# A change to a kernel

A Trainium2 kernel in raw Bass. Each change is traced through the code before it is run; then its result is given, and at the end why.

## The inputs

From the reference program:

~~~python
kernel_name = 'mk_lm_tower_d1_tok_ids1024_r4_4e2a29'
~~~

The reference program's inputs, by name, type and shape:

~~~text
x: int32 [4, 512]
L0_tok_weight: float32 [256, 50257]
L0_tok_bias: float32 [256]
L0_attn_x_r: float32 [1, 1, 256]
L0_attn_x_w: float32 [1, 1, 256]
L0_attn_x_k: float32 [1, 1, 256]
L0_attn_x_v: float32 [1, 1, 256]
L0_attn_x_a: float32 [1, 1, 256]
L0_attn_x_g: float32 [1, 1, 256]
L0_attn_w0: float32 [1, 1, 256]
L0_attn_w1: float32 [256, 64]
L0_attn_w2: float32 [64, 256]
L0_attn_a0: float32 [1, 1, 256]
L0_attn_a1: float32 [256, 64]
L0_attn_a2: float32 [64, 256]
L0_attn_v0: float32 [1, 1, 256]
L0_attn_v1: float32 [256, 32]
L0_attn_v2: float32 [32, 256]
L0_attn_g1: float32 [256, 128]
L0_attn_g2: float32 [128, 256]
L0_attn_k_k: float32 [1, 1, 256]
L0_attn_k_a: float32 [1, 1, 256]
L0_attn_r_k: float32 [4, 64]
L0_attn_Wr: float32 [256, 256]
L0_attn_Wk: float32 [256, 256]
L0_attn_Wv: float32 [256, 256]
L0_attn_Wo: float32 [256, 256]
L0_attn_ln_w: float32 [256]
L0_attn_ln_b: float32 [256]
L0_ffn_w_red: float32 [256, 16]
L0_ffn_wg: float32 [8, 16]
L0_ffn_W1: float32 [8, 256, 512]
L0_ffn_b1: float32 [8, 512]
L0_ffn_W2: float32 [8, 512, 256]
L0_ffn_b2: float32 [8, 256]
~~~

## The kernel

This version passes the check below. Parts that the changes do not touch are left out, as marked.

~~~python
from contextlib import ExitStack
import concourse.bass as bass
from concourse import mybir
F32 = mybir.dt.float32
U32 = mybir.dt.uint32
ALU = mybir.AluOpType
ACT = mybir.ActivationFunctionType
AX = mybir.AxisListType
B, T, C = 4, 512, 256
H, HS = 4, 64
L = 32
TILES = T // L
CH = 2
SLABS = TILES // CH
BLK = CH * B
NT = BLK * L
UN = 2 * CH * 2
E, HID, G = 8, 512, 16
HC = HID // 128
FT = 4
FN = FT * 128
ROUTE = """wgsq wgmax wginv lg2 topi topf count scan_t more start tiles end base passed start2 place place2 place3 owner owner2 esum""".split()
SORTED = TILES + E
DECAY = -0.6065306597126334
LN_EPS, GN_EPS = 1e-5, 0.00064
LIFT = 20
LN2 = 0.6931471805599453
ORDER = """Q.start P.k Q.X0 O.mean P.r Q.T0 P.v Q.X1 O.var P.lw Q.T1 P.vg P.la Q.X2 O.out P.w P.lg Q.T2 O.add P.a P.g Q.X3 P.norm
Q.T3 Q.W0 P.decay Q.A0 P.key Q.S0 P.ar Q.W1 P.kbd Q.A1 P.bonus P.tok0 P.tok1 P.bbd Q.S1 P.tok2 P.tok3 P.M P.tok4 P.tok5
F.xT Q.yT P.masks F.xx""".split()
AHEAD = {"O": -1, "Q": 0, "P": 1, "F": 2}
VECS = ["x_r", "x_w", "x_k", "x_v", "x_a", "x_g", "w0", "a0", "v0", "k_k", "k_a", "r_k", "ln_w", "ln_b"]
CONSTS = [("ident", 128), ("ones_bd", 128), ("mean_bd", 128), ("strict_bd", 128), ("upto", 2 * L), ("pairs", L),
          ("eye", L), ("low", 4 * L), ("half", 2), ("iota", E),
          ("blocks", 128), ("before", 128), ("tile_rows", TILES), ("tile_no", SORTED)]
def after(step):
    return ROUTE.index(step) + 1
def build(nc, table, tokens, tok_bias, cvec, consts, W, w1, w2, a1, a2, v1, v2, g1, g2, w_red, wg, W1, b1, W2, b2, sorted_x, sorted_o, out):
    ctx = ExitStack()
    with ctx:
        def sem(name):
            return ctx.enter_context(nc.semaphore(name))
        at = [0]
        WORDS = 52000
        arena = ctx.enter_context(nc.sbuf_tensor("arena", [128, WORDS], F32))
        def carve(*dims):
            n = 1
            for d in dims:
                n *= d
            flat = arena[:, at[0]:at[0] + n]
            at[0] += n
            assert at[0] <= WORDS, at[0]
            if len(dims) == 1:
                return flat
            names = "abcdef"[:len(dims)]
            return flat.rearrange(f"p ({' '.join(names)}) -> p {' '.join(names)}",
                                  **{k: d for k, d in zip(names[:-1], dims[:-1])})
        res = carve(TILES, C)
        cst = {}
# ... lines 60 to 75 left out
        w_sb = {k: carve(2, C) for k in "rkvo"}
        w1_sb, a1_sb, v1_sb, g1_sb = carve(2, 64), carve(2, 64), carve(2, 32), carve(2, 128)
        w2_sb, a2_sb, v2_sb, g2_sb = carve(C), carve(C), carve(C), carve(C)
        xT = carve(2, CH + 1, B * L)
        scan_keep = carve(2 * NT)
        mix = [carve(2, NT) for _ in range(3)]
        r, k, v = carve(2, NT), carve(2, NT), carve(2, NT)
        low_v, low_w, low_a, low_g = carve(NT), carve(NT), carve(NT), carve(NT)
        vgate, sig_w, iclr, kk = carve(2, NT), carve(2, NT), carve(2, NT), carve(2, NT)
        inv, v2nd = carve(2, NT), carve(2, NT)
        at_tmp = at[0]
        tmp, tmp2 = carve(2, NT), carve(2, NT)
        at[0] = at_tmp
        xn, xx = carve(CH, C), carve(2, BLK, L)
        invp = carve(2, BLK, L)
        b_bd, k_bd, v_bd = (carve(2, BLK, 2 * L) for _ in range(3))
        prod = [carve(2, BLK, L + 1) for _ in range(2)]
        ar = [carve(2, BLK, 2 * L) for _ in range(2)]
        a_bd = [carve(2, BLK, 2 * L) for _ in range(2)]
        gate, rtv = [carve(2, NT) for _ in range(2)], [carve(2, NT) for _ in range(2)]
        n_bd, mak_bd = [carve(UN, 128) for _ in range(2)], [carve(UN, 128) for _ in range(2)]
        b_tok, k_tok, v_tok = ([carve(UN, 128) for _ in range(2)] for _ in range(3))
        v_cmp, v_e = [carve(UN, HS) for _ in range(2)], [carve(UN, 2 * HS) for _ in range(2)]
        mrb, mrk = ([carve(UN, 2 * L) for _ in range(2)] for _ in range(2))
        u_0 = [carve(UN, L) for _ in range(2)]
        u_bd = carve(UN, 128)
        t_c, u_c, x_c = carve(UN, L), carve(UN, L), carve(UN, L)
        state = carve(2 * B, HS)
        state_bd = carve(2 * B, 128)
        w_s, sa_e, sa_bd = carve(4, HS), carve(4, 128), carve(4, 128)
        yT, yd, ysq = carve(2, NT), carve(2, NT), carve(2, NT)
        yinv = inv
        attn_end = at[0]
        at[0] = shared
        xn2 = carve(TILES, C)
        xT2 = carve(2, TILES * 128)
        red = carve(TILES * 128)
        logits, ex, onehot, picked = carve(TILES, E), carve(TILES, E), carve(TILES, E), carve(TILES, E)
        top, topf = carve(TILES, E), carve(TILES, E)
# ... lines 115 to 139 left out
        ps = ctx.enter_context(nc.psum_tensor("ps", [128, 8, 512], F32))
# ... lines 141 to 155 left out
        def unit(p, c, b):
            return (p * CH + c) * 2 + b // 2
        UPDATES = ["Q.start", "Q.T0", "Q.T1", "Q.T2", "Q.T3"]
        def pipeline(engine, emit):
            def partly(turn):
                for step in ORDER:
                    slab = turn + AHEAD[step[0]]
                    if 0 <= slab < SLABS:
                        emit(step, slab, slab % 2)
            for turn in (-2, -1, 0):
                partly(turn)
            with engine.Fori(0, SLABS // 2 - 2) as j:
                for turn in (1, 2):
                    for step in ORDER:
                        ahead = turn + AHEAD[step[0]]
                        emit(step, 2 * j + ahead, ahead % 2)
            for turn in range(SLABS - 3, SLABS + 1):
                partly(turn)
        @block.sync
        def _(sp):
# ... lines 176 to 188 left out
            for dst, src, rows in ((w2_sb, w2, 64), (a2_sb, a2, 64), (v2_sb, v2, 32), (g2_sb, g2, 128)):
                sp.dma_start(dst[0:rows, :], src[:, :]).then_inc(s["weights_in"], 16)
            sp.wait_ge(s["slab_ok"], SLABS + 1)
            sp.dma_start(wred_sb, w_red[:, :, :]).then_inc(s["ffn_in"], 16)
            sp.dma_start(wg_sb[0:E, :], wg[:, :]).then_inc(s["ffn_in"], 16)
            sp.dma_start(b2_sb[0:E, :], b2[:, :]).then_inc(s["ffn_in"], 16)
            for e in range(E):
                sp.dma_start(W1_sb[:, e * 2 * HID:(e + 1) * 2 * HID], W1[e]).then_inc(s["wexp_in"], 16)
                sp.dma_start(W2_sb[:, e * HC * C:(e + 1) * HC * C], W2[e]).then_inc(s["wexp_in"], 16)
            sp.dma_start(b1_sb, b1[:, :]).then_inc(s["wexp_in"], 16)
# ... lines 199 to 219 left out
        def _(pool):
            pool.dma_start(ids, tokens[:, :]).then_inc(s["ids_in"], 16)
            pool.wait_ge(s["ids_in"], 16)
            for t in range(TILES):
                pool.indirect_dma_start(out=res[:, t, :], out_offset=None, in_=table[:, :],
                                        in_offset=bass.IndirectOffsetOnAxis(ap=ids[:, t:t + 1], axis=0)
                                        ).then_inc(s["rows_in"], 16)
            def emit(step, i, par):
                n = i + 1
                if step == "P.v":
                    pool.wait_ge(s["v_ok"], n)
                    if not (isinstance(i, int) and i == 0):
                        pool.wait_ge(s["vbd_ok"], i)
                        pool.wait_ge(s["rtv_ok"], i)
                        pool.wait_ge(s["ubd2_ok"], 5 * i - 3)
                    nc.gpsimd.tensor_tensor(v2nd, v, v, ALU.subtract).then_inc(s["vd_ok"], 1)
                elif step == "P.vg":
                    pool.wait_ge(s["vd_ok"], n)
                    if not (isinstance(i, int) and i == 0):
                        pool.wait_ge(s["ubd2_ok"], 5 * i - 2)
                    pool.wait_ge(s["vg_ok"], n)
                    nc.gpsimd.tensor_tensor(v2nd, v2nd, vgate, ALU.mult).then_inc(s["vs_ok"], 1)
                    pool.wait_ge(s["vs_ok"], n)
                    nc.gpsimd.tensor_tensor(v2nd, v2nd, v, ALU.add).then_inc(s["v2_ok"], 1)
                elif step in ("Q.start", "Q.T0", "Q.T1", "Q.T2", "Q.T3"):
                    lvl = UPDATES.index(step)
                    last_slab = isinstance(i, int) and i == SLABS - 1
                    if lvl == 0:
                        pool.wait_ge(s["v2_ok"], n)
                    elif lvl == 2 and not last_slab:
                        pool.wait_ge(s["vd_ok"], n + 1)
                    elif lvl == 3 and not last_slab:
                        pool.wait_ge(s["v2_ok"], n + 1)
                    if lvl:
                        pool.wait_ge(s["u_ok"], 4 * i + lvl)
                    else:
                        pool.wait_ge(s["u0_ok"], n)
                    low = slice(64, 128)
                    nc.gpsimd.tensor_tensor(u_bd[low, :, 64:128].rearrange("p u (q t) -> p u q t", q=2),
                                            (u_c if lvl else u_0[par])[low].unsqueeze(2).broadcast_to([64, UN, 2, L]),
                                            cst["blocks"][low, 64:128].rearrange("p (q t) -> p q t", q=2).unsqueeze(1)
                                            .broadcast_to([64, UN, 2, L]), ALU.mult).then_inc(s["ubd2_ok"], 1)
            pool.wait_ge(s["zeroed"], 1)
            pool.wait_ge(s["consts_in"], 16 * (len(CONSTS) + 2))
            pipeline(pool, emit)
            pool.wait_ge(s["ubd2_ok"], 5 * SLABS)
            pool.wait_ge(s["cleared"], 16)
            pool.wait_ge(s["place_u"], 1)
# ... lines 268 to 278 left out
        def _(act):
# ... lines 280 to 283 left out
            def copy2(dst, bank, ready, done, n):
                act.wait_ge(s[ready], n)
                nc.scalar.copy(dst, ps[:, bank, :].rearrange("p (a t) -> p a t", a=2)).then_inc(s[done], 1)
            def sigmoid2(dst, bank, bias, ready, done, n):
                act.wait_ge(s[ready], n)
                for p in range(2):
                    last = nc.scalar.activation(dst[:, p, :], ps[:, bank, p * NT:(p + 1) * NT], ACT.Sigmoid, bias=vec[bias][:, p:p + 1])
                last.then_inc(s[done], 1)
            def halves(dst, src, done):
                for h in range(2):
                    q = slice(64 * h, 64 * h + 64)
                    last = nc.scalar.copy(dst[q, :, :, L * h:L * h + L], src[q])
                last.then_inc(s[done], 1)
            def emit(step, i, par):
# ... lines 298 to 307 left out
                elif step == "P.v":
                    copy2(v, 3, "v_ps", "v_ok", n)
                    act.wait_ge(s["lv_ps"], n)
                    nc.scalar.copy(low_v[0:32, :], ps[0:32, 0, 0:NT]).then_inc(s["lv_ok"], 1)
                elif step == "P.lw":
                    nc.scalar.preload_act_table_set("sigmoid_and_others")
# ... lines 314 to 317 left out
                elif step == "P.la":
                    act.wait_ge(s["la_ps"], n)
                    nc.scalar.copy(low_a[0:64, :], ps[0:64, 3, 0:NT]).then_inc(s["la_ok"], 1)
                elif step == "P.w":
                    sigmoid2(sig_w, 0, "w0", "w_ps", "w_ok", n)
                elif step == "P.lg":
                    act.wait_ge(s["lg_ps"], n)
                    nc.scalar.activation(low_g, ps[:, 1, 0:NT], ACT.Sigmoid).then_inc(s["lg_ok"], 1)
                elif step == "P.a":
                    sigmoid2(iclr, 2, "a0", "a_ps", "a_ok", n)
                elif step == "P.g":
                    if not (isinstance(i, int) and i == 0):
                        act.wait_ge(s["z_ok"], i)
                    copy2(gate[par], 3, "g_ps", "g_ok", n)
                elif step == "P.decay":
# ... lines 333 to 335 left out
                    nc.scalar.activation(prod[par][:, :, :, 1:L + 1], logs, ACT.Exp, scale=DECAY).then_inc(s["prod_ok"], 1)
                    nc.scalar.activation(invp, logs, ACT.Exp, scale=-DECAY).then_inc(s["invp_ok"], 1)
                    act.wait_ge(s["nmax_ok"], n)
                    nc.scalar.activation(inv, inv, ACT.Ln, scale=float(2 ** LIFT)).then_inc(s["lnk_ok"], 1)
                    act.wait_ge(s["lnk_ok"], n)
                    nc.scalar.activation(inv, inv, ACT.Exp, scale=-0.5, bias=lift).then_inc(s["nrm_ok"], 1)
                elif step == "P.key":
                    act.wait_ge(s["v2_ok"], n)
                    halves(v_bd, v2nd.rearrange("p a (b t) -> p a b t", b=BLK), "vbd_ok")
                elif step == "P.ar":
                    act.wait_ge(s["ar_ok"], n)
                    halves(a_bd[par], ar[par][:, :, :, 0:L], "abd_ok")
                elif step[:5] == "P.tok":
                    j = int(step[5])
                    act.wait_ge(s["tok_ps"], 6 * i + j + 1)
                    nc.scalar.copy((k_tok, b_tok, v_tok)[j // 2][par][:, 4 * (j % 2):4 * (j % 2) + 4, :],
                                   ps[:, j % 2, :].rearrange("p (u t) -> p u t", u=4)).then_inc(s["tok_ok"], 1)
                elif step in UPDATES:
                    lvl = UPDATES.index(step)
                    if lvl:
                        act.wait_ge(s["u_ok"], 4 * i + lvl)
                    else:
                        act.wait_ge(s["u0_ok"], n)
                    for q in (0, 1):
                        rows = slice(32 * q, 32 * q + 32)
                        last = nc.scalar.copy(u_bd[rows, :, L * q:L * q + L], (u_c if lvl else u_0[par])[rows])
                    last.then_inc(s["ubd_ok"], 1)
                elif step[:3] == "Q.W":
                    act.wait_ge(s["w_ps_c"], 2 * i + int(step[3]) + 1)
                    nc.scalar.copy(w_s, ps[:, 4, 0:256].rearrange("p (u t) -> p u t", u=4)).then_inc(s["w_ok_c"], 1)
                elif step[:3] == "Q.A":
                    act.wait_ge(s["sa_ok"], 2 * i + int(step[3]) + 1)
                    for h in range(2):
                        last = nc.scalar.activation(sa_bd[:, :, HS * h:HS * h + HS], ps[:, 5, 0:256].rearrange("p (u t) -> p u t", u=4),
# ... lines 370 to 376 left out
                        q = slice(64 * h, 64 * h + 64)
                        last = nc.scalar.copy(state_bd[q, :, HS * h:HS * h + HS], state[q])
                    last.then_inc(s["sbd_ok"], 1)
                elif step == "Q.yT":
                    nc.scalar.copy(yT.rearrange("p a (c x) -> p c a x", c=CH),
                                   ps[:, 7, :].rearrange("p (c a x) -> p c a x", c=CH, a=2)).then_inc(s["yT_ok"], 1)
                elif step == "P.masks":
                    act.wait_ge(s["vcmp_ok"], n)
                    for e in range(2):
                        q = slice(64 * e, 64 * e + 64)
                        last = nc.scalar.copy(v_e[par][q, :, HS * e:HS * e + HS], v_cmp[par][q])
                    last.then_inc(s["ve_ok"], 1)
                elif step == "O.var":
# ... lines 390 to 398 left out
            for t in range(0, TILES, FT):
                act.wait_ge(s["xT2_ps"], t // FT + 1)
                nc.scalar.copy(xT2[:, :, t * 128:(t + FT) * 128], ps[:, 0:2, :]).then_inc(s["xT2_ok"], 1)
            for t in range(TILES // FT):
                act.wait_ge(s["red_ps"], t + 1)
                nc.scalar.copy(red[0:G, t * FN:(t + 1) * FN], ps[0:G, 2 + t % 2, :]).then_inc(s["red_ok"], 1)
            act.wait_ge(s["dif_ok"], 1)
            nc.scalar.activation(ex, ex, ACT.Exp).then_inc(s["exp_ok"], 1)
            def copy_x(q, b):
                act.wait_ge(s["xsT_ps"], q + 1)
                if not isinstance(q, int) or q >= 2:
                    act.wait_ge(s["h_ps"], q - 1 if isinstance(q, int) else q + 0 - 1)
                nc.scalar.copy(x_sT[b], ps[:, b, 0:256].rearrange("p (a t) -> p a t", a=2)).then_inc(s["xsT_ok"], 1)
            def gelu_h(q, b):
                act.wait_ge(s["pre_ok"], q + 1)
                nc.scalar.activation(h_act[b], h_pre[b], ACT.Gelu).then_inc(s["act_ok"], 1)
            def copy_h(q, b):
                act.wait_ge(s["hT_ps"], q + 1)
                nc.scalar.copy(hT[b], ps[:, 4 + b, :].rearrange("p (a t) -> p a t", a=HC)).then_inc(s["hT_ok"], 1)
            copy_x(0, 0)
            gelu_h(0, 0)
# ... lines 420 to 430 left out
        def _(dve):
            V = nc.vector
# ... lines 433 to 450 left out
            for t in range(TILES):
                V.tensor_tensor(res[:, t, :], res[:, t, :], bias_rows, ALU.add).then_inc(s["biased"], 1)
            for t in range(TILES):
                dve.wait_ge(s["biased"], t + 1)
# ... lines 455 to 461 left out
            dve.wait_ge(s["rstd1_ok"], 1)
            def per_unit(mask):
                return mask.unsqueeze(1).broadcast_to([128, UN, L])
            def blocks(x):
                return x.rearrange("p a (b t) -> p a b t", b=BLK)
            def two(bank):
                return ps[:, bank, :].rearrange("p (a t) -> p a t", a=2)
            def mixed(i, j, name):
                if j >= 3:
                    dve.wait_ge(s[("k_ps", "r_ps", "lv_ps")[j - 3]], i + 1)
                for p in range(2):
                    last = V.scalar_tensor_tensor(out=mix[j % 3][:, p, :], in0=xx[:, p].rearrange("p b t -> p (b t)"),
                                                  scalar=vec[name][:, p:p + 1],
                                                  in1=xT[:, p, 1:CH + 1, :].rearrange("p c t -> p (c t)"),
                                                  op0=ALU.mult, op1=ALU.add)
                last.then_inc(s["mix_ok"], 1)
            def spread(dst, x, done):
                for h in range(2):
                    q = slice(64 * h, 64 * h + 64)
                    last = V.tensor_tensor(dst[q, :, :, L * h:L * h + L], blocks(x[q]), invp[q], ALU.mult)
                last.then_inc(s[done], 1)
            def emit(step, i, par):
                n = i + 1
                if step == "F.xT":
                    for c in range(CH):
                        t = i * CH + c
                        last = V.tensor_scalar(xn[:, c, :], res[:, t, :], moments[:, t, 0:1], rstd[:, bass.ds(t, 1)],
                                               ALU.subtract, ALU.mult)
                    last.then_inc(s["xn_ok"], 1)
                elif step == "F.xx":
                    dve.wait_ge(s["xT_ok"], n)
                    xb = xT.rearrange("p a c (b t) -> p a (c b) t", t=L)
                    V.tensor_tensor(xx[:, :, :, 1:L], xb[:, :, B:B + BLK, 0:L - 1], xb[:, :, B:B + BLK, 1:L], ALU.subtract)
                    V.tensor_tensor(xx[:, :, :, 0:1], xb[:, :, 0:BLK, L - 1:L], xb[:, :, B:B + BLK, 0:1],
                                    ALU.subtract).then_inc(s["xx_ok"], 1)
                    dve.wait_ge(s["xx_ok"], n)
                    mixed(i, 0, "x_k")
                    mixed(i, 1, "x_r")
# ... lines 500 to 515 left out
                elif step == "P.g":
                    dve.wait_ge(s["w_ok"], n)
                    V.tensor_tensor_scan(tmp2.rearrange("p a t -> p (a t)"), scan_keep, sig_w.rearrange("p a t -> p (a t)"), 0.0,
                                         ALU.mult, ALU.add).then_inc(s["scan_ok"], 1)
                elif step == "P.norm":
                    dve.wait_ge(s["nrm_ps"], n)
                    V.tensor_scalar(inv, two(0), 1e-24, None, ALU.max).then_inc(s["nmax_ok"], 1)
                elif step == "P.key":
                    dve.wait_ge(s["a_ok"], n)
# ... lines 525 to 528 left out
                    dve.wait_ge(s["t1_ok"], n)
                    V.scalar_tensor_tensor(out=k, in0=tmp2, scalar=1.0, in1=k, op0=ALU.add, op1=ALU.mult).then_inc(s["k2_ok"], 1)
                    dve.wait_ge(s["k2_ok"], n)
                    dve.wait_ge(s["r_ok"], n)
# ... lines 533 to 538 left out
                elif step == "P.ar":
                    dve.wait_ge(s["kkn_ok"], n)
                    V.tensor_tensor(ar[par][:, :, :, 0:L], blocks(kk), prod[par][:, :, :, 0:L], ALU.mult)
                    V.tensor_tensor(ar[par][:, :, :, L:2 * L], blocks(r), prod[par][:, :, :, 1:L + 1],
                                    ALU.mult).then_inc(s["ar_ok"], 1)
                    V.scalar_tensor_tensor(out=tmp2, in0=kk, scalar=-1.0, in1=iclr, op0=ALU.mult, op1=ALU.mult).then_inc(s["bn_ok"], 1)
                elif step == "P.kbd":
                    spread(k_bd, k, "kbd_ok")
# ... lines 547 to 553 left out
                elif step == "P.masks":
                    dve.wait_ge(s["m_ps"], n)
                    m1 = ps[:, 2, :].rearrange("p (u x) -> p u x", x=2 * L)
                    m2 = ps[:, 3, :].rearrange("p (u x) -> p u x", x=2 * L)
                    V.tensor_tensor(u_0[par], m1[:, :, 0:L], per_unit(cst["pairs"]), ALU.mult).then_inc(s["pairs_ok"], 1)
                    strict = cst["strict_bd"].rearrange("p (q t) -> p q t", q=4).unsqueeze(1).broadcast_to([128, UN, 4, L])
                    for dst, src in ((n_bd[par], m1), (mak_bd[par], m2)):
                        V.tensor_tensor(dst.rearrange("p u (q t) -> p u q t", q=4),
                                        src[:, :, 0:L].unsqueeze(2).broadcast_to([128, UN, 4, L]), strict, ALU.mult)
                    upto = cst["upto"].rearrange("p (e t) -> p e t", e=2).unsqueeze(1).broadcast_to([128, UN, 2, L])
                    for dst, src in ((mrb[par], m1), (mrk[par], m2)):
                        last = V.tensor_tensor(dst.rearrange("p u (e t) -> p u e t", e=2),
                                               src[:, :, L:2 * L].unsqueeze(2).broadcast_to([128, UN, 2, L]), upto, ALU.mult)
                    last.then_inc(s["masks_ok"], 1)
                    dve.wait_ge(s["pairs_ok"], n)
                    V.tensor_tensor(u_0[par], u_0[par], per_unit(cst["eye"]), ALU.add).then_inc(s["u0_ok"], 1)
                elif step == "P.tok5":
                    dve.wait_ge(s["tok_ok"], 6 * n)
                    V.tensor_tensor(v_cmp[par], v_tok[par][:, :, 0:HS], v_tok[par][:, :, HS:2 * HS], ALU.add).then_inc(s["vcmp_ok"], 1)
                elif step == "Q.start":
                    dve.wait_ge(s["u0_ok"], n)
                    V.transpose(t_c.rearrange("p u t -> p (u t)"), u_0[par].rearrange("p u t -> p (u t)")).then_inc(s["t_ok"], 1)
                elif step[:3] == "Q.X":
                    lvl = int(step[3])
                    dve.wait_ge(s["x_ps"], 4 * i + lvl + 1)
                    V.tensor_tensor(x_c, ps[:, 4, 0:UN * L].rearrange("p (u t) -> p u t", u=UN),
                                    per_unit(cst["low"][:, L * lvl:L * lvl + L]), ALU.mult).then_inc(s["x_ok"], 1)
                elif step[:3] == "Q.T":
                    lvl = int(step[3])
                    dve.wait_ge(s["t_ps"], 4 * i + lvl + 1)
                    V.tensor_tensor(t_c, ps[:, 5, 0:UN * L].rearrange("p (u t) -> p u t", u=UN), t_c, ALU.add).then_inc(s["t_ok"], 1)
                    dve.wait_ge(s["t_ok"], 5 * i + lvl + 2)
                    dve.wait_ge(s["ubd_ok"], 5 * i + lvl + 1)
                    dve.wait_ge(s["ubd2_ok"], 5 * i + lvl + 1)
                    V.transpose(u_c.rearrange("p u t -> p (u t)"), t_c.rearrange("p u t -> p (u t)")).then_inc(s["u_ok"], 1)
                elif step[:3] == "Q.A":
                    dve.wait_ge(s["sa_ps"], 2 * i + int(step[3]) + 1)
                    for e in range(2):
                        q = slice(64 * e, 64 * e + 64)
                        last = V.tensor_copy(sa_e[q, :, HS * e:HS * e + HS], ps[q, 5, 0:256].rearrange("p (u t) -> p u t", u=4))
                    last.then_inc(s["sa_ok"], 1)
                elif step[:3] == "Q.S":
                    c = int(step[3])
                    dve.wait_ge(s["s_ps"], 2 * i + c + 1)
                    V.tensor_tensor(state.rearrange("p u t -> p (u t)"), ps[:, 6, :], state.rearrange("p u t -> p (u t)"),
                                    ALU.add).then_inc(s["s_sum"], 1)
                    dve.wait_ge(s["s_sum"], 2 * i + c + 1)
                    whole = prod[par].rearrange("p a (c b) t -> p a c b t", c=CH)[:, :, c, :, L:L + 1].broadcast_to([128, 2, B, HS])
                    last = V.tensor_tensor(state.rearrange("p (a b) t -> p a b t", a=2), state.rearrange("p (a b) t -> p a b t", a=2),
                                           whole, ALU.mult)
                    last.then_inc(s["s_ok"], 1)
                elif step == "O.mean":
                    dve.wait_ge(s["mean_ps"], n)
                    V.tensor_tensor(yd, yT, two(6), ALU.subtract).then_inc(s["yd_ok"], 1)
                    dve.wait_ge(s["yd_ok"], n)
                    V.tensor_tensor(ysq, yd, yd, ALU.mult).then_inc(s["ysq_ok"], 1)
                elif step == "O.out":
                    dve.wait_ge(s["ysd_ok"], n)
                    V.tensor_tensor(yd, yd, yinv, ALU.mult).then_inc(s["yz1"], 1)
                    dve.wait_ge(s["yz1"], n)
                    for p in range(2):
                        last = V.tensor_scalar(yd[:, p, :], yd[:, p, :], vec["ln_w"][:, p:p + 1], vec["ln_b"][:, p:p + 1],
                                               ALU.mult, ALU.add)
                    last.then_inc(s["yz2"], 1)
                    dve.wait_ge(s["yz2"], n)
                    V.tensor_tensor(yd, yd, rtv[par], ALU.add).then_inc(s["yz3"], 1)
                    dve.wait_ge(s["yz3"], n)
                    V.tensor_tensor(ysq, yd, gate[par], ALU.mult).then_inc(s["z_ok"], 1)
                elif step == "O.add":
                    dve.wait_ge(s["o_ps"], n)
                    rows = res[:, bass.ds(i * CH, CH), :].rearrange("p t c -> p (t c)")
                    V.tensor_tensor(rows, ps[:, 6, :], rows, ALU.add).then_inc(s["slab_ok"], 1)
            pipeline(dve, emit)
            dve.wait_ge(s["slab_ok"], SLABS + 1)
            V.memset(ones_sb, 1.0)
            V.memset(keep_e, 1.0).then_inc(s["ffn_set"], 1)
# ... lines 630 to 720 left out
            def pre(q, b):
                e = dve.value_load(owner[0:1, bass.ds(q, 1)], min_val=0, max_val=E - 1)
                dve.wait_ge(s["h_ps"], q + 1)
                V.tensor_tensor(h_pre[b], ps[:, 2 + b, :], b1_sb[:, bass.ds(e * HID, HID)], ALU.add).then_inc(s["pre_ok"], 1)
            def result(q, b):
                dve.wait_ge(s["o2_ps"], q + 1)
                if not isinstance(q, int) or q >= 2:
                    dve.wait_ge(s[f"o_out{b}"], 16 * (q // 2) if isinstance(q, int) else (q - b) * 8)
                V.tensor_copy(o_s[b], ps[:, 6 + b, 0:C]).then_inc(s["o2_ok"], 1)
# ... lines 730 to 744 left out
            for t in range(TILES):
                dve.wait_ge(s[f"back_in{t // FT}"], 16 * FT)
                V.scalar_tensor_tensor(out=res[:, t, :], in0=back[:, t, :], scalar=score[:, t:t + 1], in1=res[:, t, :],
                                       op0=ALU.mult, op1=ALU.add).then_inc(s["final_ok"], 1)
        @block.tensor
        def _(pe):
# ... lines 751 to 753 left out
            pe.wait_ge(s["zeroed"], 1)
            def full(w, src, bank):
                for m in range(2):
                    for kt in range(2):
                        last = mm(ps[:, bank, m * NT:(m + 1) * NT], w[:, kt, m * 128:(m + 1) * 128], src[:, kt, :],
                                  start=kt == 0, stop=kt == 1)
                return last
            def down(w, src, bank, rows):
                for kt in range(2):
                    last = mm(ps[0:rows, bank, 0:NT], w[:, kt, :], src[:, kt, :], start=kt == 0, stop=kt == 1)
                return last
            def up(w, src, bank, rows):
                for m in range(2):
                    last = mm(ps[:, bank, m * NT:(m + 1) * NT], w[0:rows, m * 128:(m + 1) * 128], src[0:rows, :], start=True, stop=True)
                return last
            def over_heads(w, src, bank):
                for p in range(2):
                    last = mm(ps[:, bank, p * NT:(p + 1) * NT], w, src[:, p, :], start=True, stop=True)
                return last
            def emit(step, i, par):
                n = i + 1
                if step == "F.xT":
                    pe.wait_ge(s["xn_ok"], n)
                    if not (isinstance(i, int) and i == 0):
                        pe.wait_ge(s["tok_ok"], 6 * i)
                    for p in range(2):
                        for c in range(CH):
                            last = nc.tensor.transpose(ps[:, 0, p * NT + c * 128:p * NT + (c + 1) * 128],
                                                       xn[:, c, p * 128:(p + 1) * 128], ident)
                    last.then_inc(s["xT_ps"], 1)
                elif step == "P.k":
                    pe.wait_ge(s["mix_ok"], 6 * i + 1)
                    full(w_sb["k"], mix[0], 1).then_inc(s["k_ps"], 1)
                elif step == "P.r":
                    pe.wait_ge(s["mix_ok"], 6 * i + 2)
                    if not (isinstance(i, int) and i == 0):
                        pe.wait_ge(s["masks_ok"], i)
                    full(w_sb["r"], mix[1], 2).then_inc(s["r_ps"], 1)
                elif step == "P.v":
                    pe.wait_ge(s["mix_ok"], 6 * i + 3)
                    full(w_sb["v"], mix[2], 3).then_inc(s["v_ps"], 1)
                    pe.wait_ge(s["xT_ok"], n)
                    down(v1_sb, mix[2], 0, 32).then_inc(s["lv_ps"], 1)
                elif step == "P.lw":
                    pe.wait_ge(s["mix_ok"], 6 * i + 4)
                    pe.wait_ge(s["k_ok"], n)
                    down(w1_sb, mix[0], 1, 64).then_inc(s["lw_ps"], 1)
# ... lines 801 to 818 left out
                elif step == "P.g":
                    pe.wait_ge(s["lg_ok"], n)
                    up(g2_sb, low_g, 3, 128).then_inc(s["g_ps"], 1)
                elif step == "P.norm":
                    pe.wait_ge(s["sq_ok"], n)
                    pe.wait_ge(s["w_ok"], n)
                    over_heads(cst["ones_bd"], tmp, 0).then_inc(s["nrm_ps"], 1)
                elif step == "P.ar":
                    pe.wait_ge(s["rkr_ok"], n)
                    over_heads(cst["ones_bd"], tmp, 1).then_inc(s["rt_ps"], 1)
                elif step == "P.M":
                    pe.wait_ge(s["bbd_ok"], n)
                    pe.wait_ge(s["a_ok"], n)
                    pe.wait_ge(s["g_ok"], n)
                    for src, bank in ((b_bd, 2), (k_bd, 3)):
                        for p in range(2):
                            for u in range(BLK):
                                q, col = 64 * (u % 2), ((p * BLK + u) // 2) * 2 * L
                                last = mm(ps[q:q + 64, bank, col:col + 2 * L], src[:, p, u, :], ar[par][:, p, u, :],
                                          start=True, stop=True)
                    last.then_inc(s["m_ps"], 1)
                elif step[:5] == "P.tok":
                    j = int(step[5])
                    if j == 0:
                        pe.wait_ge(s["kbd_ok"], n)
                        pe.wait_ge(s["nmax_ok"], n)
                    elif j == 1:
                        pe.wait_ge(s["rtv_ok"], n)
                    else:
                        pe.wait_ge(s["tok_ok"], 6 * i + j - 1)
                        if j == 2:
                            pe.wait_ge(s["bbd_ok"], n)
                        if j == 4:
                            pe.wait_ge(s["vbd_ok"], n)
                    for w in range(4):
                        last = nc.tensor.transpose(ps[:, j % 2, w * 128:(w + 1) * 128],
                                                   (k_bd, b_bd, v_bd)[j // 2][:, j % 2, 2 * w:2 * w + 2, :].rearrange("p a b -> p (a b)"),
                                                   ident)
                    last.then_inc(s["tok_ps"], 1)
                elif step[:3] == "Q.X":
                    lvl = int(step[3])
                    if lvl == 0:
                        pe.wait_ge(s["masks_ok"], n)
                    pe.wait_ge(s["t_ok"], 5 * i + lvl + 1)
                    for u in range(UN):
                        last = mm(ps[:, 4, u * L:(u + 1) * L], n_bd[par][:, u, :], t_c[:, u, :], start=True, stop=True)
                    last.then_inc(s["x_ps"], 1)
                elif step[:3] == "Q.T":
                    lvl = int(step[3])
# ... lines 868 to 872 left out
                    last.then_inc(s["t_ps"], 1)
                elif step[:3] == "Q.W":
                    c = int(step[3])
                    if c:
                        pe.wait_ge(s["s_ok"], 2 * i + c)
                    else:
                        pe.wait_ge(s["vcmp_ok"], n)
                        pe.wait_ge(s["ve_ok"], n)
                        pe.wait_ge(s["abd_ok"], n)
                    for k in range(4):
                        mm(ps[:, 4, k * HS:(k + 1) * HS], mak_bd[par][:, unit(k // 2, c, 2 * (k % 2)), :],
                           v_cmp[par][:, unit(k // 2, c, 2 * (k % 2)), :], start=k == 0, stop=False, skip_group_check=True)
                    for k in range(4):
# ... lines 886 to 922 left out
                elif step == "O.mean":
                    pe.wait_ge(s["yT_ok"], n)
                    pe.wait_ge(s["s_ok"], 2 * n)
                    over_heads(cst["mean_bd"], yT, 6).then_inc(s["mean_ps"], 1)
                elif step == "O.var":
                    pe.wait_ge(s["ysq_ok"], n)
                    over_heads(cst["mean_bd"], ysq, 7).then_inc(s["var_ps"], 1)
                elif step == "O.out":
                    pe.wait_ge(s["z_ok"], n + 1)
                    for c in range(CH):
                        for p in range(2):
                            last = mm(ps[:, 6, c * C:(c + 1) * C], ysq[:, p, c * 128:(c + 1) * 128], w_sb["o"][:, p, :],
                                      start=p == 0, stop=p == 1)
                    last.then_inc(s["o_ps"], 1)
            pipeline(pe, emit)
            pe.wait_ge(s["slab_ok"], SLABS + 1)
            for t in range(0, TILES, FT):
                pe.wait_ge(s["xn2_ok"], t + FT)
                if t:
# ... lines 942 to 963 left out
            mm(ps[:, 4, 0:128], cst["before"], onehot.rearrange("p t e -> p (t e)"), start=True, stop=True)
            mm(ps[:, 4, 128:256], ones_sb, onehot.rearrange("p t e -> p (t e)"), start=True, stop=True).then_inc(s["tot_ps"], 1)
            pe.wait_ge(s["route"], after("place"))
            pe.wait_ge(s["picked_ok"], 1)
# ... lines 968 to 980 left out
            def up_x(q, b):
                pe.wait_ge(s[f"xs_in{b}"], 16 * (q // 2 + 1) if isinstance(q, int) else (q - b) * 8 + 16)
                if not isinstance(q, int) or q >= 2:
                    pe.wait_ge(s["xsT_ok"], q - 1)
                for p in range(2):
                    last = nc.tensor.transpose(ps[:, b, p * 128:(p + 1) * 128], x_s[b][:, p * 128:(p + 1) * 128], ident)
                last.then_inc(s["xsT_ps"], 1)
            def up_h(q, b):
                e = pe.value_load(owner[0:1, bass.ds(q, 1)], min_val=0, max_val=E - 1)
                pe.wait_ge(s["xsT_ok"], q + 1)
                if not isinstance(q, int) or q >= 2:
                    pe.wait_ge(s["pre_ok"], q - 1)
                for p in range(2):
                    last = mm(ps[:, 2 + b, :], x_sT[b][:, p, :], W1_sb[:, bass.ds(e * (2 * HID) + p * HID, HID)], start=p == 0, stop=p == 1)
                last.then_inc(s["h_ps"], 1)
            def turn_h(q, b):
                pe.wait_ge(s["act_ok"], q + 1)
                if not isinstance(q, int) or q >= 2:
                    pe.wait_ge(s["hT_ok"], q - 1)
                for m in range(HC):
                    last = nc.tensor.transpose(ps[:, 4 + b, m * 128:(m + 1) * 128], h_act[b][:, m * 128:(m + 1) * 128], ident)
                last.then_inc(s["hT_ps"], 1)
            def down_h(q, b):
                e = pe.value_load(owner[0:1, bass.ds(q, 1)], min_val=0, max_val=E - 1)
                pe.wait_ge(s["hT_ok"], q + 1)
                if not isinstance(q, int) or q >= 2:
                    pe.wait_ge(s["o2_ok"], q - 1)
                for m in range(HC):
                    last = mm(ps[:, 6 + b, 0:C], hT[b][:, m, :], W2_sb[:, bass.ds(e * (HC * C) + m * C, C)], start=m == 0, stop=m == HC - 1)
                last.then_inc(s["o2_ps"], 1)
# ... lines 1011 to 1026 left out
def kernel(**inputs):
# ... lines 1028 to 1031 left out
    P = "L0_attn_"
    def two(w):
        return np.ascontiguousarray(w.reshape(2, 128, -1).transpose(1, 0, 2))
# ... lines 1035 to 1073 left out
    args = [nc.dram_tensor(name, value.shape, mybir.dt.from_np(value.dtype), kind="ExternalInput").ap()
            for name, value in arrays.items()]
    args += [nc.dram_tensor(name, (SORTED * 128, C), F32, kind="Internal").ap() for name in ("sorted_x", "sorted_o")]
    args.append(nc.dram_tensor("out", (TILES, 128, C), F32, kind="ExternalOutput").ap())
# ... lines 1078 to 1081 left out
~~~

## The check

Each version is built for the chip and then run in the instruction-level simulator with its race detector on. The run must end, and the outputs must be finite and agree with the reference within bounds. A version can fail by a data race, a semaphore race, a deadlock, NaN or inf, wrong values, a read of memory that it has not written, or a refusal by the build. The simulator fills memory that was never written with NaN and refuses most reads of bytes that still belong to an earlier tile.

## Change 1, to the kernel above

~~~diff
--- before.py
+++ after.py
@@ -25,9 +25,9 @@
 LN_EPS, GN_EPS = 1e-5, 0.00064
 LIFT = 20
 LN2 = 0.6931471805599453
-ORDER = """Q.start P.k Q.X0 O.mean P.r Q.T0 P.v Q.X1 O.var P.lw Q.T1 P.vg P.la Q.X2 O.out P.w P.lg Q.T2 O.add P.a P.g Q.X3 P.norm
-Q.T3 Q.W0 P.decay Q.A0 P.key Q.S0 P.ar Q.W1 P.kbd Q.A1 P.bonus P.tok0 P.tok1 P.bbd Q.S1 P.tok2 P.tok3 P.M P.tok4 P.tok5
-F.xT Q.yT P.masks F.xx""".split()
+ORDER = """Q.start P.k O.mean P.r Q.X0 P.v Q.T0 P.vd O.var P.lw Q.X1 P.vg Q.T1 P.vgate O.z1 P.la P.w Q.X2 O.z2 P.lg P.a Q.T2
+P.vbd F.xn P.g O.out0 Q.X3 P.norm Q.T3 Q.W0 F.xT P.decay O.out1 O.add Q.A0 P.tok0 P.tok1 P.key Q.S0 P.vcmp P.ar Q.W1 P.rt P.kbd
+Q.A1 P.bonus P.tok2 P.tok3 P.bbd Q.S1 P.tok4 P.tok5 P.M F.xx P.ve Q.yT P.masks""".split()
 AHEAD = {"O": -1, "Q": 0, "P": 1, "F": 2}
 VECS = ["x_r", "x_w", "x_k", "x_v", "x_a", "x_g", "w0", "a0", "v0", "k_k", "k_a", "r_k", "ln_w", "ln_b"]
 CONSTS = [("ident", 128), ("ones_bd", 128), ("mean_bd", 128), ("strict_bd", 128), ("upto", 2 * L), ("pairs", L),
@@ -83,10 +83,8 @@
         low_v, low_w, low_a, low_g = carve(NT), carve(NT), carve(NT), carve(NT)
         vgate, sig_w, iclr, kk = carve(2, NT), carve(2, NT), carve(2, NT), carve(2, NT)
         inv, v2nd = carve(2, NT), carve(2, NT)
-        at_tmp = at[0]
         tmp, tmp2 = carve(2, NT), carve(2, NT)
-        at[0] = at_tmp
-        xn, xx = carve(CH, C), carve(2, BLK, L)
+        xx = tmp2.rearrange("p a (b t) -> p a b t", b=BLK)
         invp = carve(2, BLK, L)
         b_bd, k_bd, v_bd = (carve(2, BLK, 2 * L) for _ in range(3))
         prod = [carve(2, BLK, L + 1) for _ in range(2)]
@@ -105,6 +103,7 @@
         w_s, sa_e, sa_bd = carve(4, HS), carve(4, 128), carve(4, 128)
         yT, yd, ysq = carve(2, NT), carve(2, NT), carve(2, NT)
         yinv = inv
+        xn = yd.rearrange("p a (c t) -> p (a c t)", c=CH).rearrange("p (c x) -> p c x", c=CH)
         attn_end = at[0]
         at[0] = shared
         xn2 = carve(TILES, C)
@@ -226,14 +225,14 @@
                                         ).then_inc(s["rows_in"], 16)
             def emit(step, i, par):
                 n = i + 1
-                if step == "P.v":
+                if step == "P.vd":
                     pool.wait_ge(s["v_ok"], n)
                     if not (isinstance(i, int) and i == 0):
                         pool.wait_ge(s["vbd_ok"], i)
                         pool.wait_ge(s["rtv_ok"], i)
                         pool.wait_ge(s["ubd2_ok"], 5 * i - 3)
                     nc.gpsimd.tensor_tensor(v2nd, v, v, ALU.subtract).then_inc(s["vd_ok"], 1)
-                elif step == "P.vg":
+                elif step == "P.vgate":
                     pool.wait_ge(s["vd_ok"], n)
                     if not (isinstance(i, int) and i == 0):
                         pool.wait_ge(s["ubd2_ok"], 5 * i - 2)
@@ -339,7 +338,7 @@
                     nc.scalar.activation(inv, inv, ACT.Ln, scale=float(2 ** LIFT)).then_inc(s["lnk_ok"], 1)
                     act.wait_ge(s["lnk_ok"], n)
                     nc.scalar.activation(inv, inv, ACT.Exp, scale=-0.5, bias=lift).then_inc(s["nrm_ok"], 1)
-                elif step == "P.key":
+                elif step == "P.vbd":
                     act.wait_ge(s["v2_ok"], n)
                     halves(v_bd, v2nd.rearrange("p a (b t) -> p a b t", b=BLK), "vbd_ok")
                 elif step == "P.ar":
@@ -348,7 +347,7 @@
                 elif step[:5] == "P.tok":
                     j = int(step[5])
                     act.wait_ge(s["tok_ps"], 6 * i + j + 1)
-                    nc.scalar.copy((k_tok, b_tok, v_tok)[j // 2][par][:, 4 * (j % 2):4 * (j % 2) + 4, :],
+                    nc.scalar.copy((v_tok, k_tok, b_tok)[j // 2][par][:, 4 * (j % 2):4 * (j % 2) + 4, :],
                                    ps[:, j % 2, :].rearrange("p (u t) -> p u t", u=4)).then_inc(s["tok_ok"], 1)
                 elif step in UPDATES:
                     lvl = UPDATES.index(step)
@@ -380,7 +379,7 @@
                 elif step == "Q.yT":
                     nc.scalar.copy(yT.rearrange("p a (c x) -> p c a x", c=CH),
                                    ps[:, 7, :].rearrange("p (c a x) -> p c a x", c=CH, a=2)).then_inc(s["yT_ok"], 1)
-                elif step == "P.masks":
+                elif step == "P.ve":
                     act.wait_ge(s["vcmp_ok"], n)
                     for e in range(2):
                         q = slice(64 * e, 64 * e + 64)
@@ -482,7 +481,7 @@
                 last.then_inc(s[done], 1)
             def emit(step, i, par):
                 n = i + 1
-                if step == "F.xT":
+                if step == "F.xn":
                     for c in range(CH):
                         t = i * CH + c
                         last = V.tensor_scalar(xn[:, c, :], res[:, t, :], moments[:, t, 0:1], rstd[:, bass.ds(t, 1)],
@@ -557,18 +556,18 @@
                     m2 = ps[:, 3, :].rearrange("p (u x) -> p u x", x=2 * L)
                     V.tensor_tensor(u_0[par], m1[:, :, 0:L], per_unit(cst["pairs"]), ALU.mult).then_inc(s["pairs_ok"], 1)
                     strict = cst["strict_bd"].rearrange("p (q t) -> p q t", q=4).unsqueeze(1).broadcast_to([128, UN, 4, L])
-                    for dst, src in ((n_bd[par], m1), (mak_bd[par], m2)):
-                        V.tensor_tensor(dst.rearrange("p u (q t) -> p u q t", q=4),
+                    upto = cst["upto"].rearrange("p (e t) -> p e t", e=2).unsqueeze(1).broadcast_to([128, UN, 2, L])
+                    for own, other, src in ((n_bd[par], mrb[par], m1), (mak_bd[par], mrk[par], m2)):
+                        V.tensor_tensor(own.rearrange("p u (q t) -> p u q t", q=4),
                                         src[:, :, 0:L].unsqueeze(2).broadcast_to([128, UN, 4, L]), strict, ALU.mult)
-                    upto = cst["upto"].rearrange("p (e t) -> p e t", e=2).unsqueeze(1).broadcast_to([128, UN, 2, L])
-                    for dst, src in ((mrb[par], m1), (mrk[par], m2)):
-                        last = V.tensor_tensor(dst.rearrange("p u (e t) -> p u e t", e=2),
-                                               src[:, :, L:2 * L].unsqueeze(2).broadcast_to([128, UN, 2, L]), upto, ALU.mult)
-                    last.then_inc(s["masks_ok"], 1)
-                    dve.wait_ge(s["pairs_ok"], n)
-                    V.tensor_tensor(u_0[par], u_0[par], per_unit(cst["eye"]), ALU.add).then_inc(s["u0_ok"], 1)
-                elif step == "P.tok5":
-                    dve.wait_ge(s["tok_ok"], 6 * n)
+                        V.tensor_tensor(other.rearrange("p u (e t) -> p u e t", e=2),
+                                        src[:, :, L:2 * L].unsqueeze(2).broadcast_to([128, UN, 2, L]), upto,
+                                        ALU.mult).then_inc(s["masks_ok"], 1)
+                        if src is m1:
+                            dve.wait_ge(s["pairs_ok"], n)
+                            V.tensor_tensor(u_0[par], u_0[par], per_unit(cst["eye"]), ALU.add).then_inc(s["u0_ok"], 1)
+                elif step == "P.vcmp":
+                    dve.wait_ge(s["tok_ok"], 6 * i + 2)
                     V.tensor_tensor(v_cmp[par], v_tok[par][:, :, 0:HS], v_tok[par][:, :, HS:2 * HS], ALU.add).then_inc(s["vcmp_ok"], 1)
                 elif step == "Q.start":
                     dve.wait_ge(s["u0_ok"], n)
@@ -607,7 +606,7 @@
                     V.tensor_tensor(yd, yT, two(6), ALU.subtract).then_inc(s["yd_ok"], 1)
                     dve.wait_ge(s["yd_ok"], n)
                     V.tensor_tensor(ysq, yd, yd, ALU.mult).then_inc(s["ysq_ok"], 1)
-                elif step == "O.out":
+                elif step == "O.z1":
                     dve.wait_ge(s["ysd_ok"], n)
                     V.tensor_tensor(yd, yd, yinv, ALU.mult).then_inc(s["yz1"], 1)
                     dve.wait_ge(s["yz1"], n)
@@ -615,12 +614,13 @@
                         last = V.tensor_scalar(yd[:, p, :], yd[:, p, :], vec["ln_w"][:, p:p + 1], vec["ln_b"][:, p:p + 1],
                                                ALU.mult, ALU.add)
                     last.then_inc(s["yz2"], 1)
+                elif step == "O.z2":
                     dve.wait_ge(s["yz2"], n)
                     V.tensor_tensor(yd, yd, rtv[par], ALU.add).then_inc(s["yz3"], 1)
                     dve.wait_ge(s["yz3"], n)
                     V.tensor_tensor(ysq, yd, gate[par], ALU.mult).then_inc(s["z_ok"], 1)
                 elif step == "O.add":
-                    dve.wait_ge(s["o_ps"], n)
+                    dve.wait_ge(s["o_ps"], 2 * n)
                     rows = res[:, bass.ds(i * CH, CH), :].rearrange("p t c -> p (t c)")
                     V.tensor_tensor(rows, ps[:, 6, :], rows, ALU.add).then_inc(s["slab_ok"], 1)
             pipeline(dve, emit)
@@ -775,7 +775,7 @@
                 if step == "F.xT":
                     pe.wait_ge(s["xn_ok"], n)
                     if not (isinstance(i, int) and i == 0):
-                        pe.wait_ge(s["tok_ok"], 6 * i)
+                        pe.wait_ge(s["nmax_ok"], i)
                     for p in range(2):
                         for c in range(CH):
                             last = nc.tensor.transpose(ps[:, 0, p * NT + c * 128:p * NT + (c + 1) * 128],
@@ -783,14 +783,18 @@
                     last.then_inc(s["xT_ps"], 1)
                 elif step == "P.k":
                     pe.wait_ge(s["mix_ok"], 6 * i + 1)
+                    if not (isinstance(i, int) and i == 0):
+                        pe.wait_ge(s["tok_ok"], 6 * i)
                     full(w_sb["k"], mix[0], 1).then_inc(s["k_ps"], 1)
                 elif step == "P.r":
                     pe.wait_ge(s["mix_ok"], 6 * i + 2)
                     if not (isinstance(i, int) and i == 0):
-                        pe.wait_ge(s["masks_ok"], i)
+                        pe.wait_ge(s["masks_ok"], 2 * i - 1)
                     full(w_sb["r"], mix[1], 2).then_inc(s["r_ps"], 1)
                 elif step == "P.v":
                     pe.wait_ge(s["mix_ok"], 6 * i + 3)
+                    if not (isinstance(i, int) and i == 0):
+                        pe.wait_ge(s["masks_ok"], 2 * i)
                     full(w_sb["v"], mix[2], 3).then_inc(s["v_ps"], 1)
                     pe.wait_ge(s["xT_ok"], n)
                     down(v1_sb, mix[2], 0, 32).then_inc(s["lv_ps"], 1)
@@ -823,8 +827,9 @@
                     pe.wait_ge(s["sq_ok"], n)
                     pe.wait_ge(s["w_ok"], n)
                     over_heads(cst["ones_bd"], tmp, 0).then_inc(s["nrm_ps"], 1)
-                elif step == "P.ar":
+                elif step == "P.rt":
                     pe.wait_ge(s["rkr_ok"], n)
+                    pe.wait_ge(s["tok_ok"], 6 * i + 2)
                     over_heads(cst["ones_bd"], tmp, 1).then_inc(s["rt_ps"], 1)
                 elif step == "P.M":
                     pe.wait_ge(s["bbd_ok"], n)
@@ -840,25 +845,28 @@
                 elif step[:5] == "P.tok":
                     j = int(step[5])
                     if j == 0:
-                        pe.wait_ge(s["kbd_ok"], n)
+                        pe.wait_ge(s["vbd_ok"], n)
                         pe.wait_ge(s["nmax_ok"], n)
+                        pe.wait_ge(s["xT_ok"], min(n + 1, SLABS) if isinstance(n, int) else n + 1)
                     elif j == 1:
+                        pe.wait_ge(s["lg_ok"], n)
+                    elif j == 3:
                         pe.wait_ge(s["rtv_ok"], n)
                     else:
                         pe.wait_ge(s["tok_ok"], 6 * i + j - 1)
                         if j == 2:
+                            pe.wait_ge(s["kbd_ok"], n)
+                        if j == 4:
                             pe.wait_ge(s["bbd_ok"], n)
-                        if j == 4:
-                            pe.wait_ge(s["vbd_ok"], n)
                     for w in range(4):
                         last = nc.tensor.transpose(ps[:, j % 2, w * 128:(w + 1) * 128],
-                                                   (k_bd, b_bd, v_bd)[j // 2][:, j % 2, 2 * w:2 * w + 2, :].rearrange("p a b -> p (a b)"),
+                                                   (v_bd, k_bd, b_bd)[j // 2][:, j % 2, 2 * w:2 * w + 2, :].rearrange("p a b -> p (a b)"),
                                                    ident)
                     last.then_inc(s["tok_ps"], 1)
                 elif step[:3] == "Q.X":
                     lvl = int(step[3])
                     if lvl == 0:
-                        pe.wait_ge(s["masks_ok"], n)
+                        pe.wait_ge(s["masks_ok"], 2 * i + 1)
                     pe.wait_ge(s["t_ok"], 5 * i + lvl + 1)
                     for u in range(UN):
                         last = mm(ps[:, 4, u * L:(u + 1) * L], n_bd[par][:, u, :], t_c[:, u, :], start=True, stop=True)
@@ -876,6 +884,7 @@
                     if c:
                         pe.wait_ge(s["s_ok"], 2 * i + c)
                     else:
+                        pe.wait_ge(s["masks_ok"], 2 * n)
                         pe.wait_ge(s["vcmp_ok"], n)
                         pe.wait_ge(s["ve_ok"], n)
                         pe.wait_ge(s["abd_ok"], n)
@@ -927,12 +936,13 @@
                 elif step == "O.var":
                     pe.wait_ge(s["ysq_ok"], n)
                     over_heads(cst["mean_bd"], ysq, 7).then_inc(s["var_ps"], 1)
-                elif step == "O.out":
-                    pe.wait_ge(s["z_ok"], n + 1)
-                    for c in range(CH):
-                        for p in range(2):
-                            last = mm(ps[:, 6, c * C:(c + 1) * C], ysq[:, p, c * 128:(c + 1) * 128], w_sb["o"][:, p, :],
-                                      start=p == 0, stop=p == 1)
+                elif step[:5] == "O.out":
+                    c = int(step[5])
+                    if c == 0:
+                        pe.wait_ge(s["z_ok"], n + 1)
+                    for p in range(2):
+                        last = mm(ps[:, 6, c * C:(c + 1) * C], ysq[:, p, c * 128:(c + 1) * 128], w_sb["o"][:, p, :],
+                                  start=p == 0, stop=p == 1)
                     last.then_inc(s["o_ps"], 1)
             pipeline(pe, emit)
             pe.wait_ge(s["slab_ok"], SLABS + 1)
~~~

### Trace

1. Hunks in order.
- ORDER is rewritten: new names P.vd, P.vgate, P.vbd, P.vcmp, P.ve, P.rt, F.xn, O.z1, O.z2, O.out0, O.out1. F.xT and F.xx move earlier.
- Space: tmp and tmp2 keep their words; xx becomes a view of tmp2, xn a view of yd.
- Pool: P.v becomes P.vd, P.vg becomes P.vgate. ACT: v_bd is filled at P.vbd; tokens come in order v, k, b; v_e is filled at P.ve.
- DVE: xn at F.xn; masks_ok now rises twice a slab; v_cmp waits `6 * i + 2`; O.out splits; O.add waits `2 * n`.
- PE: F.xT waits nmax_ok; P.k, P.r, P.v get waits; rt moves to P.rt; P.tok waits change; Q.X0 and Q.W0 waits change; O.out runs in two halves on bank 6.

2. Space and views. The old xn took CH*C = 512 words and xx 2*8*32 = 512, laid over tmp and tmp2 of 512 each. The total does not move, and xx sat on tmp2 before as well. yd is 2*256 = 512 contiguous words, split as 2 x 256 for xn. The shapes fit.

3. Does xn collide with yd? In a turn DVE runs O.mean, O.z1, O.z2 for slab turn-1, then F.xn for slab turn+2. The last yd read is `V.tensor_tensor(ysq, yd, gate[par], ALU.mult)`, ahead of F.xn on the same strict-FIFO queue. PE reads xn at F.xT. The next yd write is O.mean of the next turn, after `dve.wait_ge(s["mean_ps"], n)`. That matmul follows the F.xT transposes on PE, and the Trainium skill's TensorE page says matmuls complete in program order. In turns -2 to 0, where O is absent, F.xx has waited xT_ok before the next F.xn. xn is safe.

4. Does xx overwrite tmp2 too early? The scan writes tmp2 at P.g, and tmp2 is rewritten at P.key and P.ar. The P.bbd lines are left out, but P.bbd precedes F.xx in ORDER. From F.xx on, mixed reads xx until the next P.g. PE waits mix_ok for the printed P steps ahead of that. Nothing printed uses tmp2 in P.ve, Q.yT or P.masks.

5. xT has a single copy; is it overwritten while mixed still reads it? The ACT lines for F.xT are left out. The transposes need xn_ok from F.xn, after P.lg and P.a in ORDER. The P.lg lines on PE are left out, but lg_ok is waited at P.g on PE, ahead of F.xT, and low_g needs the sixth mix. So xT_ps follows the last mixed, and the copy follows xT_ps.

6. Bank 0 for slab i: P.v (lv), P.w, P.norm, then F.xT of slab i+1, tok0, tok2, tok4. F.xT of i+1 waits nmax_ok i+1, the DVE read of the norm. tok0 waits `min(n + 1, SLABS)` on xT_ok: slab 0 waits 2, slab 5 (last in the loop) 7, slab 7 waits 8. Slab i+1's F.xT lies earlier in the same turn, so no wait points forward. tok2 waits tok_ok 6i+1, tok4 waits 6i+3, and the next P.k waits 6(i+1) before the next P.v. The bank is handed on cleanly.

7. Bank 1: P.k, P.lw, P.lg, tok1, rt, tok3, tok5. tok1 waits lg_ok n. rt waits tok_ok 6i+2, which is tok1 copied. tok3 takes its own branch with only rtv_ok n; is a missing tok_ok a hole? rtv_ok follows rt_ps, which followed tok_ok 6i+2, and its k_bd was waited at tok2. tok5 waits 6i+4, tok3 copied. All handovers have a wait.

8. Sources of the transposes. tok0 waits vbd_ok (P.vbd earlier), tok2 waits kbd_ok (P.kbd earlier), tok4 waits bbd_ok (P.bbd earlier). Both tuples are reordered alike to v, k, b. ACT refills v_bd only after its own previous tok waits, and DVE refills k_bd and b_bd after m_ps, whose matmuls follow tok5 on PE.

9. v_cmp used to wait for all six tokens, so vcmp_ok once covered k_tok and b_tok for Q.S. Now it covers v_tok only. For slabs 0 to 6, P.k of slab i+1 waits tok_ok 6(i+1) in the same turn, ahead of Q.S. For slab 7 no P.k exists. There `pe.wait_ge(s["ve_ok"], n)` at Q.W0 serves: P.ve on ACT follows the tok5 copy in ORDER, and the ACT queue is FIFO. The last slab is covered as well.

10. masks_ok: slab i leaves 2i+1 after mrb and 2i+2 after mrk. P.r waits 2i-1, the bank 2 reads of slab i-1; P.v waits 2i, its bank 3 reads. For slab 1 that is 1 and 2. Q.X0 waits 2i+1 (n_bd written) and Q.W0 waits 2n before mak_bd is read. u_0 still waits pairs_ok before the in-place add, and `src is m1` holds for the first tuple.

11. Bank 6: O.out0 waits z_ok n+1, the offset kept from before. O.out1 starts a group in the other 256 columns after the first group ended, so clearing has_written harms no open sum. No printed step between writes bank 6; Q.S0 comes after O.add. Two increments a slab against `2 * n`: slab 0 waits 2, slab 7 waits 16. The slab_ok wait of Q.S lies in lines left out.

12. Pool counts. P.vd of slab i waits ubd2_ok 5i-3; Q.start and Q.T0 of slab i-1 precede it, giving 5(i-1)+2. P.vgate waits 5i-2, with Q.T1 before it. Q.T1 waits vd_ok n+1 and Q.T2 waits v2_ok n+1, both issued earlier. No cycle appears.

13. inv also serves as yinv. ACT writes it at O.var, DVE reads it at O.z1, and P.norm on DVE overwrites it later. gate[par] is refilled by ACT after z_ok i, following O.z2 in ORDER. rtv[par] is read at O.z2 before P.bonus. Order holds.

14. Weighing: every changed wait has an earlier producer, and each bank and alias has an ordering line. The riskiest access is the last slab's Q.S reading k_tok and b_tok, closed by ve_ok at Q.W0; next is xn over yd, closed by mean_ps. What remains is a stale count in a left-out line. The forecast is that it passes.

Verdict before the run: it passes the check (chance of passing: 82 in 100).

### Result

The version failed with a data race.

~~~text
RaceCondition: Single-core race (core 0)
WRITE(arena) without proper synchronization with prior op READ(arena) which is DVE instruction #106, but this WRITE is only synchronized with DVE instructions through #102.
Prior Instruction I-1435 : DVE TensorTensor wait:S[bn_ok]>=1 out=[dt.float32@arena_set+19521:[[52000, 64], [64, 16], [1, 32]]] in=[dt.float32@arena_set+18497:[[52000, 64], [1, 512]], dt.float32@arena_set+19009:[[52000, 64], [1, 512]]] op=AluOpType.mult 
Current Instruction I-1438 : DVE TensorTensor wait:S[xT_ok]>=2 out=[dt.float32@arena_set+18498:[[52000, 128], [32, 16], [1, 31]]] in=[dt.float32@arena_set+9665:[[52000, 128], [384, 2], [32, 8], [1, 31]], dt.float32@arena_set+9666:[[52000, 128], [384, 2], [32, 8], [1, 31]]] op=AluOpType.subtract 
~~~

## Trying a fix

I-1435 is the prior read, DVE #106: after `bn_ok>=1` it reads tmp2 (arena 18497) and writes 19521, which is likely P.bbd's `spread` of slab 0. I-1438 is the write: F.xx of slab 1, waiting `xT_ok>=2`, writes xx from 18498, the same words. DVE is ordered only through #102. The new ORDER set this off: F.xT now precedes P.bbd and no longer waits `tok_ok`, so xT_ok says nothing about P.bbd. Queue order is not completion. F.xx must wait for bbd_ok of slab i-1, count i, which covers both halves of `spread` and leaves F.xT early. The xn view has the same slip: F.xn of slab i overwrites yd after O.z2 of slab i-3, unwaited. With the offset in `z_ok`, `n + 1`, that is count i-1.

~~~diff
--- before.py
+++ after.py
@@ -483,4 +483,6 @@
                 n = i + 1
                 if step == "F.xn":
+                    if not (isinstance(i, int) and i < 3):
+                        dve.wait_ge(s["z_ok"], i - 1)
                     for c in range(CH):
                         t = i * CH + c
@@ -489,4 +491,6 @@
                     last.then_inc(s["xn_ok"], 1)
                 elif step == "F.xx":
+                    if not (isinstance(i, int) and i == 0):
+                        dve.wait_ge(s["bbd_ok"], i)
                     dve.wait_ge(s["xT_ok"], n)
                     xb = xT.rearrange("p a c (b t) -> p a (c b) t", t=L)
~~~

Both waits name increments that DVE issued earlier in the same turn: P.bbd of slab i-1 before F.xx, and O.z2 of slab i-3 before F.xn. They should order the overwrites and cannot close a cycle. The loop's first F slab is 3, so the skipped cases are all plain integers. The count i-1 rests on one likely early increment of z_ok. The larger risk is another same-engine hazard in left-out lines that the reordering exposed. Chance of passing: 74 in 100.

The patched version passed the check.

The run confirms that the first fault is gone; nothing ran on a chip. The `bbd_ok` wait cures it, giving up only F.xx starting before the spread ends. "unwaited" is false for F.xn: Q.T2, after O.z2, waits `t_ok` from a later DVE instruction. So the `z_ok` wait, its count resting on left-out lines, is untested alone and likely redundant. F.xx behind P.masks would serve too.

## Why change 1 failed

The message's rule is that a DVE write needs a wait or an explicit drain proving DVE's earlier read of the same words finished. Before the change P.masks' `m_ps` wait, behind PE's `bbd_ok` wait, gave F.xx that proof. Later turns get it from Q.S1's `s_sum` wait; this turn has no Q slab. The Trainium skill's VectorE page measures stale same-engine read-after-write; this race is a write after a read, and no run shown tells whether a chip would suffer from it.

The trace in hindsight. Step 4 went wrong. It found the right place, then closed it with "The P.bbd lines are left out, but P.bbd precedes F.xx in ORDER". Queue position was taken as completion, and no wait was quoted between the last read of `tmp2` and the write of `xx`.

The printed code was enough to raise the doubt, though the late read itself is in left-out lines: `P.key` and `P.ar` show `tmp2` in use late, and F.xx waits only `xT_ok`. Comparing the two ORDER strings shows F.xx leaving its place behind `m_ps`. A trace of turn -1, where Q is absent, would have shown no printed DVE wait between P.bbd and F.xx that covers the spread.

Step 3 also leaned on "the same strict-FIFO queue" for `xn` over `yd`. The better ground is Q.T2's wait, present in each turn where F.xn follows an O.z2. No run tested it without the patched version's `z_ok` wait. Step 14's claim that "each bank and alias has an ordering line" is false for `xx` over `tmp2`, and its ranking missed that alias entirely.

To carry over. When a step is moved earlier in a raw semaphore schedule and writes an aliased buffer, name the wait that proves the last read finished, even on the same engine, and test it in the prologue turns where other steps and their waits are absent.
